# A change to a kernel

A Trainium2 kernel in raw Bass. Each change is traced through the code before it is run; then its result is given, and at the end why.

## The inputs

From the reference program:

~~~python
kernel_name = 'mk_perceiver_d1_seqx_r4_23d271'
~~~

The reference program's inputs, by name, type and shape:

~~~text
x: float32 [1, 128, 256]
ctx_1024: float32 [1, 12544, 256]
L0_xattn_Wq: float32 [256, 512]
L0_xattn_bq: float32 [512]
L0_xattn_Wk: float32 [256, 512]
L0_xattn_bk: float32 [512]
L0_xattn_Wv: float32 [256, 256]
L0_xattn_bv: float32 [256]
L0_xattn_Wo: float32 [256, 256]
L0_xattn_bo: float32 [256]
L0_xattn_pos_bias: float32 [1, 16, 1, 1]
L0_attn_W_in: float32 [256, 1024]
L0_attn_conv_w: float32 [512, 1, 4]
L0_attn_W_x: float32 [512, 32]
L0_attn_W_dt: float32 [16, 512]
L0_attn_b_dt: float32 [512]
L0_attn_W_Bp: float32 [16, 512]
L0_attn_D_param: float32 [512]
L0_attn_W_out: float32 [512, 256]
L0_ffn_k0: bool [512, 1024]
L0_ffn_k1: bool [1024, 1024]
L0_ffn_k2: bool [1024, 256]
L0_ffn_s0: float32 []
L0_ffn_s1: float32 []
L0_ffn_s2: float32 []
~~~

## The kernel

This version passes the check below. Parts that the changes do not touch are left out, as marked.

~~~python
import math
from contextlib import ExitStack
import concourse.bass as bass
from concourse import mybir
FP32 = mybir.dt.float32
BF16 = mybir.dt.bfloat16
F32R = mybir.dt.float32r
U8 = mybir.dt.uint8
I32 = mybir.dt.int32
ACT = mybir.ActivationFunctionType
ALU = mybir.AluOpType
AX = mybir.AxisListType
P = 128
D = 256
DK = D // P
H = 16
R = 32
DH = D // H
VW = DH + 1
VT = 128
TOPK = 32
S_LEN = 12544
TC = 7
TW = TC * P
HW = TW // 2
NT = S_LEN // TW
SUB = HW // 2
NSUB = TW // SUB
G = H * R // P
NPART = 3
RP = R * NPART
TURN_G = 2
C0 = 4
KRING = 7
QUAD = 32
NQ = P // QUAD
DI = 512
DS = 16
CI = DI // P
TAPS = 4
F1 = 1024
NEG = -3.0e38
EPS = 1e-5
LINKS = 11
FLAG_T = 9
def perceiver_block(nc, a, out):
    ctx = ExitStack()
    with ctx:
        def sb(name, shape, dt=FP32):
            return ctx.enter_context(nc.sbuf_tensor(name, shape, dt))
        def pb(name, shape):
            return ctx.enter_context(nc.psum_tensor(name, shape, FP32))
        def sem(name):
            return ctx.enter_context(nc.semaphore(name))
        key_rows = nc.dram_tensor("key_rows", (H * RP, S_LEN), BF16, kind="Internal").ap()
        key_parts = key_rows.rearrange("(n s) c -> n s c", s=NPART)
        qry_rows = nc.dram_tensor("qry_rows", (H * RP, 2, P), BF16, kind="Internal").ap()
        qry_again = nc.dram_tensor("qry_again", (H * R, 2, P), BF16, kind="Internal").ap()
        qry_parts = qry_rows.rearrange("(g p s) b q -> p g s b q", g=G, s=NPART)
        qry_fourth = qry_again.rearrange("(g p) b q -> p g b q", g=G)
        value_rows = nc.dram_tensor("value_rows", (H, P, NT * VT), FP32, kind="Internal").ap()
        def sb_below(name, shape, dt):
            with nc.sbuf_tensor(name, shape, dt) as tensor:
                return tensor
        ctx_split = sb_below("ctx_split", [P, 2, 2, DK, TW], F32R)
        scores2 = sb("scores", [P, 2, NT * TW])
        wkv_split = sb_below("wkv_split", [P, 2, DK * (G * P + D)], F32R)
        vhead = sb("vhead", [P, 2, NT, VT])
        outT = sb("outT", [P, H + 1, P])
        select = sb("select", [P, VW])
        kring = sb("kring", [P, KRING * TW], BF16)
        probs = sb("probs", [P, 4, TW])
        pt = sb("pt", [P, 2, TW])
        qstack = sb("qstack", [P, H, 2, P], BF16)
# ... lines 75 to 89 left out
        pos = sb("pos", [P, H])
        nbias = sb("nbias", [P, 2])
        thr = sb("thr", [P, 2])
        rowmax = sb("rowmax", [P, 2])
# ... lines 94 to 102 left out
        sc = sb("sc", [P, 3])
        sflat = scores2[:, :, :].rearrange("p a n -> p (a n)")
        at = [2 * 2 * DK * TW]
        def view(base, lo, n):
            return base[:, lo:lo + n]
        def place(n):
            v = view(sflat, at[0], n)
            at[0] += n
            return v
# ... lines 112 to 118 left out
        vtile = [v.rearrange("p (h n) -> p h n", h=H)[:, :, 0:TC * VW].rearrange("p h (c w) -> p h c w", c=TC)
                 for v in vfull]
        wkv = probs[:, :, :].rearrange("p a n -> p (a n)")[:, 0:DK * (G * P + D)]
        wk = wkv[:, 0:DK * G * P].rearrange("p (k n) -> p k n", k=DK)
        wv = wkv[:, DK * G * P:].rearrange("p (k n) -> p k n", k=DK)
# ... lines 124 to 136 left out
        def room(n):
            v = view(sflat, NT * TW + vt[0], n)
            vt[0] += n
            return v
# ... lines 141 to 147 left out
        z_sb, conv, conv2, u, e1, e2, dt, sp, absd, keep, hs, y, bp, ub, sz = [c4() for _ in range(15)]
        xp = room(P)
        FT = F1 // P
        FB = FT // 2
# ... lines 152 to 177 left out
        psH = (psO, psM)
        assert NT % 4 == 2 and KRING * 2 == NT
        s_bq = sem("query_bias_and_pos_in")
        s_ld = sem("last_stage_parameters_in")
# ... lines 182 to 200 left out
        s_qs = sem("q_stack_loaded")
        s_tp = sem("ctx_transposed")
        s_ch = sem("ctxT_high_ready")
        s_ct = sem("ctxT_ready")
# ... lines 205 to 208 left out
        s_k3 = sem("key_part3_ready")
        s_kw = [sem(f"key_rows_written{g}") for g in range(G)]
        s_vm = sem("values_projected")
        s_v = sem("values_ready")
        s_kin = [sem(f"key_tile_in{i}") for i in range(KRING)]
        s_mm = sem("scores_in_psum")
        s_cp = sem("scores_in_sbuf")
        s_exp = sem("exp_ready")
        s_msf = sem("masked_first_chunks")
        s_msk = sem("masked_ready")
        s_t1 = sem("probs_transposed")
        s_e0 = sem("pt_ready")
        s_pv = sem("weighted_sum_added")
# ... lines 222 to 236 left out
        T = {n: sem(n) for n in (
# ... lines 238 to 244 left out
        KW = 16 * NPART
        SMALL = 11
        def flat(v):
            return v.rearrange("p c n -> p (c n)")
        def slot(par, t):
            return (t + 2 * par) % 4
        def turned(hB, t):
            return psAf if isinstance(hB, int) and hB >= H - 2 and t % 2 else psTf
        def xc_bank(c):
            return psA[c // 2][:, c % 2, 0:P]
        def scalar_tail(act):
            def wait(n):
                act.wait_ge(T[n], 1)
            def f(dst, src, func, done, **kw):
                nc.scalar.activation(dst, src, func, **kw).then_inc(T[done], 1)
# ... lines 260 to 265 left out
            for c in range(CI):
                act.wait_ge(T["xc_done"], c + 1)
                f(xpad[:, c, TAPS:], xc_bank(c), ACT.Copy, "xpad_ready")
            for j in range(2):
                act.wait_ge(T["conv_ready"], 2 * (j + 1))
                f(flat(e1[:, 2 * j:2 * j + 2, :]), flat(conv[:, 2 * j:2 * j + 2, :]), ACT.Exp, "u_exp", scale=-1.0)
            wait("z_done")
            f(flat(z_sb), psT[:, 0, :], ACT.Copy, "z_taken")
            wait("z_taken")
            f(flat(e2), flat(z_sb), ACT.Exp, "z_exp", scale=-1.0)
            wait("abs_ready")
            f(flat(sp), flat(absd), ACT.Exp, "dt_exp", scale=-1.0)
            wait("dt_exp")
            f(flat(sp), flat(sp), ACT.Ln, "dt_ln", bias=ones[:, :])
            wait("var2")
            f(rstd[:, 0:1], mv[:, 1:2], ACT.Sqrt, "std2")
            wait("x2n_turned")
            f(flat(x2nT), psM[:, 0:D], ACT.Copy, "x2nT_ready")
        def add_column_tiles(heads):
            for h in heads:
                last = nc.tensor.matmul(psA[0][:, 0, h * VW:(h + 1) * VW], outT[:, h + 1, :], select[:, :],
                                        start=True, stop=True)
            return last
        def tensor_tail(pe):
            def turn_rows(src, ready, done):
                pe.wait_ge(*ready)
                for k in range(DK):
                    last = nc.tensor.transpose(psM[:, k * P:(k + 1) * P], src[:, k * P:(k + 1) * P], ident[:, :])
                last.then_inc(T[done], 1)
# ... lines 295 to 331 left out
            def products(w, parts, ps, fts, ks, rows):
                for ft in fts:
                    for k in ks:
                        for i in range(3):
                            last = nc.tensor.matmul(ps[:, ft // FB, (ft % FB) * P:(ft % FB + 1) * P],
                                                    w[:, k, ft * P:(ft + 1) * P], parts[i][:, k * P:(k + 1) * P],
                                                    start=(ft % FB == 0 and k == 0 and i == 0),
                                                    stop=(ft % FB == FB - 1 and k == rows - 1 and i == 2))
                return last
# ... lines 341 to 356 left out
        def vector_tail(dve):
            cnt = [0]
            def link(ins):
                cnt[0] += 1
                ins.then_inc(s_dv, 1)
                dve.wait_ge(s_dv, cnt[0])
            def each(make, chunks=range(CI)):
                for c in chunks:
                    cnt[0] += 1
                    make(c).then_inc(s_dv, 1)
                dve.wait_ge(s_dv, cnt[0])
            V = nc.vector
            def norm(src, dst, var, std, ready):
                link(V.bn_stats(stats[:, :], src))
                link(V.bn_aggr(mv[:, :], stats[:, :]))
                V.tensor_scalar(mv[:, 1:2], mv[:, 1:2], EPS, None, ALU.add).then_inc(T[var], 1)
                dve.wait_ge(T[std], 1)
                link(V.reciprocal(rstd[:, 1:2], rstd[:, 0:1]))
                V.tensor_scalar(dst, src, mv[:, 0:1], rstd[:, 1:2], ALU.subtract, ALU.mult).then_inc(T[ready], 1)
# ... lines 376 to 392 left out
                for j in range(1, TAPS):
                    src, dst = (conv2, conv) if j % 2 else (conv, conv2)
                    if j < TAPS - 1:
                        each(lambda c: V.scalar_tensor_tensor(out=dst[:, c, :], in0=xpad[:, c, 1 + j:1 + j + P],
                                                              scalar=cw[:, c, j:j + 1], in1=src[:, c, :], op0=ALU.mult,
                                                              op1=ALU.add), pair)
                for c in pair:
                    V.scalar_tensor_tensor(out=conv[:, c, :], in0=xpad[:, c, TAPS:TAPS + P], scalar=cw[:, c, TAPS - 1:TAPS],
                                           in1=conv2[:, c, :], op0=ALU.mult, op1=ALU.add).then_inc(T["conv_ready"], 1)
            for j in range(2):
                e1j, cj, uj = [flat(v[:, 2 * j:2 * j + 2, :]) for v in (e1, conv, u)]
                dve.wait_ge(T["u_exp"], j + 1)
                link(V.tensor_scalar(e1j, e1j, 1.0, None, ALU.add))
                link(V.reciprocal(e1j, e1j))
                V.tensor_tensor(out=uj, in0=cj, in1=e1j, op=ALU.mult).then_inc(T["u_ready"], 1)
            dve.wait_ge(T["low_rank_done"], 1)
            V.tensor_copy(xp[0:2 * DS, :], psM[0:2 * DS, 0:P]).then_inc(T["xp_ready"], 1)
            dve.wait_ge(T["z_exp"], 1)
            link(V.tensor_scalar(flat(e2), flat(e2), 1.0, None, ALU.add))
            half = [flat(e2[:, 2 * j:2 * j + 2, :]) for j in range(2)]
            link(V.reciprocal(half[0], half[0]))
            dve.wait_ge(T["dt_done"], 1)
            each(lambda c: V.tensor_scalar(dt[:, c, :], psT[:, 1, c * P:(c + 1) * P], bdt[:, c:c + 1], None, ALU.add))
            link(V.tensor_scalar(flat(e1), flat(dt), -1.0, None, ALU.mult))
            V.tensor_tensor(out=flat(absd), in0=flat(dt), in1=flat(e1), op=ALU.max).then_inc(T["abs_ready"], 1)
            dve.wait_ge(T["bp_done"], 1)
            dve.wait_ge(T["u_ready"], 2)
            link(V.tensor_tensor(out=flat(ub), in0=psT[:, 0, :], in1=flat(u), op=ALU.mult))
            link(V.reciprocal(half[1], half[1]))
            link(V.tensor_tensor(out=flat(sz), in0=flat(z_sb), in1=flat(e2), op=ALU.mult))
            dve.wait_ge(T["dt_ln"], 1)
            link(V.scalar_tensor_tensor(out=flat(dt), in0=flat(dt), scalar=0.0, in1=flat(sp), op0=ALU.max,
                                        op1=ALU.add))
            link(V.tensor_scalar(flat(dt), flat(dt), 1e-4, 1.0, ALU.max, ALU.min))
            link(V.tensor_scalar(flat(keep), flat(dt), -1.0, 1.0, ALU.mult, ALU.add))
            for pair in (range(0, 2), range(2, 4)):
                each(lambda c: V.tensor_tensor_scan(hs[:, c, :], keep[:, c, :], ub[:, c, :], 0.0, ALU.mult, ALU.add), pair)
                each(lambda c: V.scalar_tensor_tensor(out=y[:, c, :], in0=u[:, c, :], scalar=dpar[:, c:c + 1],
                                                      in1=hs[:, c, :], op0=ALU.mult, op1=ALU.add), pair)
                yj, szj = [flat(v[:, pair[0]:pair[0] + 2, :]) for v in (y, sz)]
                V.tensor_tensor(out=yj, in0=yj, in1=szj, op=ALU.mult).then_inc(T["y_ready"], 1)
            dve.wait_ge(T["mix_done"], 1)
            link(V.tensor_tensor(out=x2, in0=psO[:, 0:D], in1=x1, op=ALU.add))
            norm(x2, x2n, "var2", "std2", "x2n_ready")
            def parts(src, cols, dst, done):
                p1, p2, p3 = [d[:, cols] for d in dst]
                r = frest[:, cols]
                link(V.tensor_copy(p1, src))
                link(V.tensor_tensor(out=r, in0=src, in1=p1, op=ALU.subtract))
                link(V.tensor_copy(p2, r))
                V.tensor_tensor(out=p3, in0=r, in1=p2, op=ALU.subtract).then_inc(T[done], 1)
            dve.wait_ge(T["x2nT_ready"], 1)
            parts(flat(x2nT), slice(0, D), hp[0], "in_parts")
            for i, (ps, ready, done) in enumerate(((psA[0], "ffn0_done", "h0_parts"), (psA[1], "ffn1_done", "h1_parts"))):
                for b in range(2):
                    cols = slice(b * FB * P, (b + 1) * FB * P)
                    dve.wait_ge(T[ready], b + 1)
                    link(V.tensor_scalar(f32h[i][:, cols], ps[:, b, :], sc[:, i:i + 1], 0.0, ALU.mult, ALU.max))
                    parts(f32h[i][:, cols], cols, hp[i + 1], done)
            dve.wait_ge(T["ffn2_done"], 1)
            V.scalar_tensor_tensor(out=fin, in0=psO[:, 0:D], scalar=sc[:, 2:3], in1=x2, op0=ALU.mult,
                                   op1=ALU.add).then_inc(T["output"], 1)
        @block.sync
        def _(sp):
            def load_ctx(t, i):
                src = a["ctx_1024"][0][bass.ds(t * TW, TW), :] if not isinstance(t, int) \
                    else a["ctx_1024"][0][t * TW:(t + 1) * TW, :]
                sp.dma_start(ctx_sb[i], src.rearrange("(c p) d -> p c d", p=P)).then_inc(s_ctx[i], 16)
            def weights(dst, name, done):
                sp.dma_start(dst, a[name].rearrange("(k p) n -> p k n", p=P)).then_inc(done, 16)
            load_ctx(0, 0)
            weights(wk, "L0_xattn_Wk", s_wload)
            weights(wv, "L0_xattn_Wv", s_wload)
            sp.dma_start(x0[:, :], a["x"][0]).then_inc(s_x0, 16)
            load_ctx(1, 1)
            weights(wq, "L0_xattn_Wq", s_wq)
            def key_writes(t):
                for g in range(G):
                    u = G * t + g
                    cols = bass.ds(t * TW, TW)
                    rows = slice(g * P, (g + 1) * P)
                    sp.wait_ge(s_k1, u + 1)
                    sp.dma_start(key_parts[rows, 0, cols], part1[g]).then_inc(s_kw[g], 16)
                    sp.wait_ge(s_k2, u + 1)
                    sp.dma_start(key_parts[rows, 1, cols], part2[g]).then_inc(s_kw[g], 16)
                    sp.wait_ge(s_k3, u + 1)
                    sp.dma_start(key_parts[rows, 2, cols], part3[g]).then_inc(s_kw[g], 16)
            def value_writes(t, i):
                sp.wait_ge(s_v, TC * (t + 1))
                sp.dma_start(value_rows[:, :, bass.ds(t * VT, VT)].rearrange("h p n -> p h n"),
                             vfull[i].rearrange("p (h n) -> p h n", h=H)).then_inc(s_vw[i], 16)
            for t in range(2):
                sp.wait_ge(s_tp, 2 * (t + 1))
                load_ctx(t + 2, t)
                key_writes(t)
                value_writes(t, t)
            sp.wait_ge(s_qp, 6)
            for n in range(NPART):
                sp.dma_start(qry_parts[:, :, n, :, :], qstage[:, n]).then_inc(s_qw, 16)
            sp.dma_start(qry_fourth, qstage[:, NPART]).then_inc(s_qw, 16)
            with sp.Fori(1, NT // 2 - 1) as i:
                for j in range(2):
                    sp.wait_ge(s_tp, 2 * (2 * i + j + 1))
                    load_ctx(2 * i + j + 2, j)
                    key_writes(2 * i + j)
                    value_writes(2 * i + j, j)
            sp.wait_ge(s_qw, 16 * (NPART + 1))
            sp.dma_start(qstack[0:RP, :, :, :], qry_rows.rearrange("(h p) b q -> p h b q", p=RP)).then_inc(s_qs, 16)
            sp.dma_start(qstack[RP:P, :, :, :], qry_again.rearrange("(h p) b q -> p h b q", p=R)).then_inc(s_qs, 16)
            def stream(h, t):
                cols = slice(t * TW, (t + 1) * TW)
                slot = slice((t % KRING) * TW, (t % KRING + 1) * TW)
                sp.dma_start(kring[0:RP, slot], key_rows[bass.ds(h * RP, RP), cols]).then_inc(s_kin[t % KRING], 16)
                sp.dma_start(kring[RP:P, slot], key_parts[bass.ds(h * R, R), 0, cols]).then_inc(s_kin[t % KRING], 16)
            for t in range(NT - 2, NT):
                key_writes(t)
                value_writes(t, t % 2)
                if t == NT - 2:
                    sp.wait_ge(s_kw[0], KW * (NT - 2))
                    for n in range(KRING):
                        stream(0, n)
            sp.wait_ge(s_kw[0], KW * NT)
            for t in range(KRING, NT):
                sp.wait_ge(s_mm, t - KRING + 1)
                stream(0, t)
            for g in range(1, G):
                sp.wait_ge(s_kw[g], KW * NT)
            with sp.Fori(1, H) as h:
                for t in range(NT):
                    sp.wait_ge(s_mm, h * NT + (t - KRING + 1))
                    stream(h, t)
            def bcast(dst, src, n):
                sp.dma_start(dst, src.rearrange("(o n) -> o n", o=1).broadcast_to([P, n])).then_inc(s_ld, 16)
            def cols(dst, src):
                sp.dma_start(dst, src.rearrange("(g p) -> p g", p=P), allow_slow_non_contiguous=True)\
                    .then_inc(s_ld, 16)
            bcast(bo_bc[:, :], a["L0_xattn_bo"], D)
            sp.dma_start(wo[:, :, :], a["L0_xattn_Wo"].rearrange("(k p) n -> p k n", p=P)).then_inc(s_ld, 16)
            sp.dma_start(cw[:, :, :], a["L0_attn_conv_w"].rearrange("(c p) o k -> p c (o k)", p=P)).then_inc(s_ld, 16)
            sp.dma_start(wx[:, :, :], a["L0_attn_W_x"].rearrange("(c p) n -> p c n", p=P)).then_inc(s_ld, 16)
            sp.wait_ge(s_one, 4)
            sp.dma_start(wlow[0:DS, 0, :], a["L0_attn_W_dt"]).then_inc(s_ld, 16)
            sp.dma_start(wlow[DS:2 * DS, 1, :], a["L0_attn_W_Bp"]).then_inc(s_ld, 16)
            cols(bdt[:, :], a["L0_attn_b_dt"])
            cols(dpar[:, :], a["L0_attn_D_param"])
            for i in range(3):
                bcast(sc[:, i:i + 1], a[f"L0_ffn_s{i}"], 1)
            sp.wait_ge(s_mm, H * NT)
            sp.dma_start(w_in, a["L0_attn_W_in"].rearrange("(k p) n -> p k n", p=P)).then_inc(s_w3, 16)
            sp.dma_start(w_out, a["L0_attn_W_out"].rearrange("(k p) n -> p k n", p=P)).then_inc(s_w3, 16)
            sp.wait_ge(s_msk, (H - 2) * NT + W8T)
            for k, lo, rows, n in (("L0_ffn_k0", 0, K0R, F1), ("L0_ffn_k1", o1, K1R, F1), ("L0_ffn_k2", o2, K2R, D)):
                sp.dma_start(w8[:, lo:lo + rows * n].rearrange("p (k n) -> p k n", k=rows),
                             a[k].rearrange("(k p) n -> p k n", p=P)).then_inc(s_w8, 16)
            sp.wait_ge(T["output"], 1)
            sp.dma_start(out[0], fin).then_inc(s_out, 16)
            sp.wait_ge(s_out, 16)
        @block.gpsimd
        def _(pool):
            nc.gpsimd.memset(ident[:, :], 0.0).then_inc(s_id, 1)
            nc.gpsimd.memset(ones[:, :], 1.0).then_inc(s_one, 1)
            pool.wait_ge(s_id, 1)
            nc.gpsimd.affine_select(out=ident[:, :], in_=ident[:, :], compare_op=ALU.not_equal, fill=1.0, base=0,
                                    pattern=[[-1, P]], channel_multiplier=1).then_inc(s_id, 1)
            for i in range(2):
                nc.gpsimd.memset(vfull[i], 1.0).then_inc(s_one, 1)
            nc.gpsimd.memset(wlow[:, :, :], 0.0).then_inc(s_one, 1)
            def third_part(t, g):
                pool.wait_ge(s_k2, G * t + g + 1)
                if not (isinstance(t, int) and t == 0):
                    pool.wait_ge(s_kw[g], KW * t)
                nc.gpsimd.tensor_tensor(out=part3[g], in0=rest[g % 2], in1=part2[g],
                                        op=ALU.subtract).then_inc(s_k3, 1)
            for g in range(G):
                third_part(0, g)
            with pool.Fori(1, NT) as t:
                for g in range(G):
                    third_part(t, g)
            for i in range(2):
                pool.wait_ge(s_vw[i], 16 * NT // 2)
            for i in range(2):
                pool.dma_start(vhead[:, i, :, :].rearrange("p t n -> p (t n)"), value_rows[i]).then_inc(s_vin[i], 16)
            with pool.Fori(0, (H - 2) // 2) as i:
                for j in range(2):
                    pool.wait_ge(s_pv, (2 * i + j + 1) * NT + 2)
                    pool.dma_start(vhead[:, j, :, :].rearrange("p t n -> p (t n)"),
                                   value_rows[bass.ds(2 * i + j + 2, 1)].rearrange("o p n -> (o p) n"))\
                        .then_inc(s_vin[j], 16)
            pool.wait_ge(s_w8, 48)
            pool.wait_ge(s_msk, (H - 1) * NT)
            for j in range(2):
                nc.gpsimd.tensor_scalar(w0x[:, j * b1:(j + 1) * b1], w8[:, j * b1:(j + 1) * b1], 1.0, 0.0, ALU.mult,
                                        ALU.add).then_inc(s_wx, 1)
            pool.wait_ge(s_wx, 2)
            nc.gpsimd.tensor_tensor(out=wb[:, 0:b1], in0=w0x[:, 0:b1], in1=w0x[:, b1:2 * b1],
                                    op=ALU.subtract).then_inc(s_wb, 1)
            for dst, lo, n in ((b1, o1, o2 - o1), (b2, o2, K2R * D)):
                nc.gpsimd.tensor_scalar(wb[:, dst:dst + n], w8[:, lo:lo + n], 2.0, -1.0, ALU.mult,
                                        ALU.add).then_inc(s_wb, 1)
        @block.scalar
        def _(act):
            def bcast(dst, src, n, done):
                act.dma_start(dst, src.rearrange("(o n) -> o n", o=1).broadcast_to([P, n])).then_inc(done, 16)
            def cols(dst, src, done):
                act.dma_start(dst, src.rearrange("(g p) -> p g", p=P), allow_slow_non_contiguous=True)\
                    .then_inc(done, 16)
            cols(bk[:, :], a["L0_xattn_bk"], s_bkv)
            bcast(bv_bc, a["L0_xattn_bv"], D, s_bkv)
            cols(bq[:, :], a["L0_xattn_bq"], s_bq)
            bcast(pos[:, :], a["L0_xattn_pos_bias"].rearrange("a h b c -> (a h b c)"), H, s_bq)
            def take_ctxT(t, i, k):
                act.wait_ge(s_tp, 2 * t + k + 1)
                if k == 0:
                    act.wait_ge(s_vm, TC * t)
                nc.scalar.activation(ctxT_hi[i][:, k, :], psTf[:, 0:TW], ACT.Copy).then_inc(s_ch, 1)
            def take_part1(t, g):
                u = G * t + g
                act.wait_ge(s_kp, u + 1)
                if not (isinstance(t, int) and t == 0):
                    act.wait_ge(s_kw[g], KW * t)
                nc.scalar.activation(part1[g].rearrange("p (a n) -> p a n", a=2), psA[g % 2][:, :, 0:HW],
                                     ACT.Identity, bias=bk[:, g:g + 1]).then_inc(s_k1, 1)
            def take_part2(t, g):
                act.wait_ge(s_r, G * t + g + 3)
                nc.scalar.activation(part2[g], rest[g % 2], ACT.Copy).then_inc(s_k2, 1)
            def key_tile(t, i, more):
                if more:
                    take_ctxT(t + 1, 1 - i, 0)
                for g in range(G):
                    if more and g == TURN_G:
                        take_ctxT(t + 1, 1 - i, 1)
                    take_part1(t, g)
                    if g > 0:
                        take_part2(t, g - 1)
                take_part2(t, G - 1)
            take_ctxT(0, 0, 0)
            act.wait_ge(s_wload, 32)
            nc.scalar.activation(wkv_hi, wkv, ACT.Copy).then_inc(s_wh, 1)
            take_ctxT(0, 0, 1)
            act.wait_ge(s_bkv, 32)
            act.wait_ge(s_sv, 1)
            nc.scalar.activation(rstd[:, 0:1], mv[:, 1:2], ACT.Sqrt).then_inc(s_sq, 1)
            key_tile(0, 0, True)
            act.wait_ge(s_xt, 1)
            nc.scalar.activation(xnT[:, :, :], psM[:, 0:D].rearrange("p (k n) -> p k n", k=DK),
                                 ACT.Copy).then_inc(s_xc, 1)
            key_tile(1, 1, True)
            with act.Fori(1, NT // 2 - 1) as i:
                for j in range(2):
                    key_tile(2 * i + j, j, True)
            key_tile(NT - 2, 0, True)
            key_tile(NT - 1, 1, False)
            def copy_scores(hA, par, t):
                n = hA * NT + t
                act.wait_ge(s_mm, n + 1)
                if not (isinstance(hA, int) and hA < 2):
                    act.wait_ge(s_msk, n - 2 * NT + 1)
                elif t == 0 and par == 0:
                    act.wait_ge(s_v, TC * NT)
                elif par == 0 and (t + 1) * TW > rest_at and t * TW <= rest_at:
                    act.wait_ge(s_k3, G * NT)
                elif t == 0:
                    for g in range(G):
                        act.wait_ge(s_kw[g], KW * NT)
                    for i in range(2):
                        act.wait_ge(s_vw[i], 8 * NT)
                nc.scalar.activation(scores2[:, par, t * TW:(t + 1) * TW].rearrange("p (a n) -> p a n", a=2),
                                     psA[t % 2][:, :, 0:HW], ACT.Copy).then_inc(s_cp, 1)
            def exps(hB, par, t):
                m = hB * NT + t
                if t == 0:
                    act.wait_ge(s_thr, hB + 1)
                act.wait_ge(s_t1, m + 2)
                n = slot(par, t)
                nc.scalar.activation(probs[:, n:n + 2, :].rearrange("p a n -> p (a n)"),
                                     scores2[:, par, t * TW:(t + 2) * TW], ACT.Exp,
                                     bias=nbias[:, par:par + 1]).then_inc(s_exp, 2)
            def take_pt(hB, t):
                m = hB * NT + t
                act.wait_ge(s_pv, m + 1)
                act.wait_ge(s_t1, m + 5)
                nc.scalar.activation(pt[:, t % 2, :], turned(hB, t)[:, 0:TW], ACT.Copy).then_inc(s_e0, 1)
            def head(hB, hA, par, more=True):
                for t in range(NT):
                    if hB is not None and t % 2 == 1 and t + 1 < NT:
                        exps(hB, par, t + 1)
                    elif hB is not None and t % 2 == 1 and more:
                        exps(hB + 1, 1 - par, t + 1 - NT)
                    if hA is not None:
                        copy_scores(hA, par, t)
                    if hB is not None:
                        take_pt(hB, t)
            for par in range(2):
                head(None, par, par)
            exps(0, 0, 0)
            with act.Fori(0, H // 2 - 1) as i:
                for par in range(2):
                    head(2 * i + par, 2 * i + par + 2, par)
            head(H - 2, None, 0)
            head(H - 1, None, 1, more=False)
            scalar_tail(act)
        @block.tensor
        def _(pe):
            pe.sem_inc(s_vm, TC)
            pe.sem_inc(s_t1, 4)
            pe.sem_inc(s_pv, 2)
            pe.sem_inc(s_e0, 1)
            pe.sem_inc(s_oev, 1)
            pe.wait_ge(s_id, 2)
            def turn_queries():
                pe.wait_ge(s_xn, 1)
                pe.wait_ge(s_v, TC)
                for k in range(DK):
                    last = nc.tensor.transpose(psM[:, k * P:(k + 1) * P], xn[:, k * P:(k + 1) * P], ident[:, :])
                last.then_inc(s_xt, 1)
            def project_queries():
                pe.wait_ge(s_wq, 16)
                pe.wait_ge(s_v, TC + 2 * TURN_G)
                for g in range(G):
                    for k in range(DK):
                        last = nc.tensor.matmul(psO[:, g * P:(g + 1) * P], wq[:, k, g * P:(g + 1) * P], xnT[:, k, :],
                                                start=(k == 0), stop=(k == DK - 1))
                last.then_inc(s_qm, 1)
            def turn_ctx(t, i, k):
                if k == 0:
                    n = (t // 2 + 1) if isinstance(t, int) else None
                    pe.wait_ge(s_ctx[i], 16 * n if n is not None else 8 * (t - i) + 16)
                pe.wait_ge(s_ct, 2 * t + k)
                for c in range(TC):
                    last = nc.tensor.transpose(psTf[:, c * P:(c + 1) * P], ctx_sb[i][:, c, k * P:(k + 1) * P],
                                               ident[:, :])
                last.then_inc(s_tp, 1)
            def project_keys(t, i, g):
                if g == 0:
                    pe.wait_ge(s_ct, 2 * t + 2)
                pe.wait_ge(s_r, G * t + g + 1)
                for a_ in range(2):
                    for k in range(DK):
                        for n, (w, x) in enumerate(((wk_hi, ctxT_hi), (wk_hi, ctxT_lo), (wk_lo, ctxT_hi))):
                            last = nc.tensor.matmul(psA[g % 2][:, a_, 0:HW], w[:, k, g * P:(g + 1) * P],
                                                    x[i][:, k, a_ * HW:(a_ + 1) * HW],
                                                    start=(k == 0 and n == 0), stop=(k == DK - 1 and n == 2))
                last.then_inc(s_kp, 1)
            def project_values(t, i, chunks):
                for c in chunks:
                    w = TC * t + c
                    bank = (psO, psM)[c % 2]
                    if c == 0 and not (isinstance(w, int) and w == 0):
                        pe.wait_ge(s_v, w)
                    elif c > 1:
                        pe.wait_ge(s_v, w - 1)
                    for k in range(DK):
                        for n, (x, w) in enumerate(((ctxT_hi, wv_hi), (ctxT_hi, wv_lo), (ctxT_lo, wv_hi))):
                            last = nc.tensor.matmul(bank[:, 0:D], x[i][:, k, c * P:(c + 1) * P], w[:, k, :],
                                                    start=(k == 0 and n == 0), stop=(k == DK - 1 and n == 2))
                    last.then_inc(s_vm, 1)
            def key_tile(t, i, more):
                if more:
                    turn_ctx(t + 1, 1 - i, 0)
                for g in range(G):
                    if more and g == TURN_G:
                        turn_ctx(t + 1, 1 - i, 1)
                    if isinstance(t, int) and t == 1 and g == TURN_G:
                        project_queries()
                    project_keys(t, i, g)
                    if isinstance(t, int) and t == 1 and g == 0:
                        pe.wait_ge(s_xc, 1)
                    if isinstance(t, int) and t == 1 and g == TURN_G:
                        pe.wait_ge(s_qt, 1)
                    project_values(t, i, range(2 * g, min(2 * g + 2, TC)))
            turn_ctx(0, 0, 0)
            turn_ctx(0, 0, 1)
            pe.wait_ge(s_ws, 1)
            key_tile(0, 0, True)
            turn_queries()
            key_tile(1, 1, True)
            with pe.Fori(1, NT // 2 - 1) as i:
                for j in range(2):
                    key_tile(2 * i + j, j, True)
            key_tile(NT - 2, 0, True)
            key_tile(NT - 1, 1, False)
            def score_tile(hA, t):
                n = hA * NT + t
                pe.wait_ge(s_kin[t % KRING], 32 * (2 * hA + t // KRING + 1))
                if not (isinstance(hA, int) and n < 2):
                    pe.wait_ge(s_cp, n - 1)
                for a_ in range(2):
                    cols = kring[:, (t % KRING) * TW + a_ * HW:(t % KRING) * TW + (a_ + 1) * HW]
                    for b in range(2):
                        lhsT = qstack[:, hA, b, :] if isinstance(hA, int) else qstack[:, bass.ds(hA, 1), b, :]\
                            .rearrange("p o q -> p (o q)")
                        last = nc.tensor.matmul(psA[t % 2][:, a_, 0:HW], lhsT, cols, start=(b == 0), stop=(b == 1))
                last.then_inc(s_mm, 1)
            def turn(hB, hB_par, t):
                m = hB * NT + t
# ... lines 788 to 792 left out
                if halves and t == 1 and hB == H - 2:
                    pe.wait_ge(s_cp, H * NT)
                elif halves and m > (H - 2) * NT:
                    pe.wait_ge(s_e0, m)
                else:
                    pe.wait_ge(s_e0, m + 1)
                for c in range(TC):
                    if halves and c == C0:
                        pe.wait_ge(s_msk, m + 1)
                    last = nc.tensor.transpose(turned(hB, t)[:, c * P:(c + 1) * P], probs[:, slot(hB_par, t), c * P:(c + 1) * P],
                                               ident[:, :])
                last.then_inc(s_t1, 1)
            def weigh(hB, par, t):
                m = hB * NT + t
                pe.wait_ge(s_e0, m + 2)
                if t == 0:
                    pe.wait_ge(s_oev, hB + 1)
                    pe.wait_ge(s_vin[par], 16 * (hB + 2 - par) // 2 if isinstance(hB, int) else 8 * (hB + 2 - par))
                for c in range(TC):
                    q = c % NQ
                    last = nc.tensor.matmul(psH[par][QUAD * q:QUAD * q + VW, 0:P], vhead[:, par, t, c * VW:(c + 1) * VW],
                                            pt[:, t % 2, c * P:(c + 1) * P], start=(t == 0 and c < NQ),
                                            stop=(t == NT - 1 and c >= TC - NQ))
                last.then_inc(s_pv, 1)
            def sum_flags(hT, par):
                pe.wait_ge(s_fl, hT + 1)
                nc.tensor.matmul(psH[par][0:1, 2 * P:2 * P + 1], flag[:, 0:1], ones[:, :], start=True, stop=True)\
                    .then_inc(s_fs, 1)
            def head(hB, hA, hT, par, more=True):
                for t in range(NT):
                    if hB is not None:
                        turn(hB, par, t)
                    if hA is not None and t + 1 < NT:
                        score_tile(hA, t + 1)
                    elif hA is not None and more:
                        score_tile(hA + 1, 0)
                    if hB is not None and t > 0:
                        weigh(hB, par, t - 1)
                    if hA is None and hT is None and t == NT // 2:
                        pe.wait_ge(s_oev, H + 1)
                        pe.wait_ge(s_cp, H * NT)
                        add_column_tiles(range(H - 1))
                    if hT is not None and t == FLAG_T:
                        sum_flags(hT, 1 - par)
                if hB is not None:
                    weigh(hB, par, NT - 1)
            pe.wait_ge(s_v, TC * NT)
# ... lines 840 to 842 left out
            head(None, 1, 0, 1)
            with pe.Fori(0, H // 2 - 2) as i:
                for par in range(2):
                    head(2 * i + par, 2 * i + par + 2, 2 * i + par + 1, par)
            head(H - 4, H - 2, H - 3, 0)
            head(H - 3, H - 1, H - 2, 1, more=False)
            head(H - 2, None, H - 1, 0)
            head(H - 1, None, None, 1)
            tensor_tail(pe)
        @block.vector
        def _(dve):
            dve.sem_inc(s_r, 2)
            n_ln = [0]
            def link(ins):
                n_ln[0] += 1
                ins.then_inc(s_ln, 1)
                dve.wait_ge(s_ln, n_ln[0])
            def query_variance():
                dve.wait_ge(s_x0, 16)
                link(nc.vector.bn_stats(stats[:, :], x0[:, :]))
                link(nc.vector.bn_aggr(mv[:, :], stats[:, :]))
                nc.vector.tensor_scalar(mv[:, 1:2], mv[:, 1:2], EPS, None, ALU.add).then_inc(s_sv, 1)
            def query_norm():
                dve.wait_ge(s_sq, 1)
                link(nc.vector.reciprocal(rstd[:, 1:2], rstd[:, 0:1]))
                nc.vector.tensor_scalar(xn[:, :], x0[:, :], mv[:, 0:1], rstd[:, 1:2], ALU.subtract,
                                        ALU.mult).then_inc(s_xn, 1)
            def take_queries():
                dve.wait_ge(s_bq, 32)
                dve.wait_ge(s_qm, 1)
                for g in range(G):
                    link(nc.vector.tensor_scalar(qf[:, g * P:(g + 1) * P], psO[:, g * P:(g + 1) * P], bq[:, g:g + 1],
                                                 1.0 / math.sqrt(R), ALU.add, ALU.mult))
                dve.sem_inc(s_qt, 1)
            def query_parts():
                V = nc.vector
# ... lines 879 to 893 left out
            def take_low(t, i, k):
                dve.wait_ge(s_ch, 2 * t + k + 1)
                nc.vector.tensor_tensor(out=ctxT_lo[i][:, k, :], in0=psTf[:, 0:TW], in1=ctxT_hi[i][:, k, :],
                                        op=ALU.subtract).then_inc(s_ct, 1)
            def key_tile(t, i, more, between=None):
                if more:
                    take_low(t + 1, 1 - i, 0)
                for g in range(G):
                    if more and g == TURN_G:
                        take_low(t + 1, 1 - i, 1)
                    if g == TURN_G and between:
                        between()
                    u = G * t + g
                    dve.wait_ge(s_k1, u + 1)
                    if not (isinstance(t, int) and u < 2):
                        dve.wait_ge(s_k3, u - 1)
                    nc.vector.scalar_tensor_tensor(
                        out=rest[g % 2].rearrange("p (a n) -> p a n", a=2), in0=psA[g % 2][:, :, 0:HW],
                        scalar=bk[:, g:g + 1], in1=part1[g].rearrange("p (a n) -> p a n", a=2),
                        op0=ALU.add, op1=ALU.subtract).then_inc(s_r, 1)
                    for c in range(2 * g, min(2 * g + 2, TC)):
                        w = TC * t + c
                        dve.wait_ge(s_vm, w + 1 + TC)
                        if c == 0 and not (isinstance(t, int) and t < 2):
                            dve.wait_ge(s_vw[i], 8 * (t - i))
                        nc.vector.tensor_tensor(out=vtile[i][:, :, c, 0:DH],
# ... lines 920 to 932 left out
            query_parts()
            with dve.Fori(1, NT // 2 - 1) as i:
                for j in range(2):
                    key_tile(2 * i + j, j, True)
            key_tile(NT - 2, 0, True)
            key_tile(NT - 1, 1, False)
            def mask_first(hB, par, t):
                dve.wait_ge(s_exp, hB * NT + t + 1)
                n = slot(par, t)
                for lo, hi, done in ((0, C0 * P, s_msf), (C0 * P, TW, s_msk)):
                    nc.vector.scalar_tensor_tensor(
                        out=probs[:, n, lo:hi], in0=scores2[:, par, t * TW + lo:t * TW + hi], scalar=thr[:, par:par + 1],
                        in1=probs[:, n, lo:hi], op0=ALU.is_ge, op1=ALU.mult).then_inc(done, 1)
            def mask_pair(hB, par, t):
                n = slot(par, t)
                dve.wait_ge(s_exp, hB * NT + t + 2)
                both = probs[:, n:n + 2, :].rearrange("p a n -> p (a n)")
                nc.vector.scalar_tensor_tensor(out=both, in0=scores2[:, par, t * TW:(t + 2) * TW],
                                               scalar=thr[:, par:par + 1], in1=both, op0=ALU.is_ge,
                                               op1=ALU.mult).then_inc(s_msk, 2)
            def take_candidates(hA, par, first, count):
                for i in range(first, first + count):
                    if i == first or i % NSUB == 0:
                        dve.wait_ge(s_cp, hA * NT + i // NSUB + 1)
                        dve.nop(nofuse=True)
                    nc.vector.max(cand[:, par, 8 * i:8 * i + 8],
                                  scores2[:, par, i * SUB:(i + 1) * SUB]).then_inc(s_max, 1)
            def threshold_steps(hT, par):
                c = cand[:, par, :]
                step = [0]
                def done():
                    dve.wait_ge(s_lk, hT * LINKS + step[0])
                    dve.nop(nofuse=True)
                def count(ins):
                    step[0] += 1
                    ins.then_inc(s_lk, 1)
                def bound():
                    dve.wait_ge(s_max, (hT + 1) * NT * NSUB)
                    count(nc.vector.tensor_reduce(flag[:, 1:2], c.rearrange("p (s e) -> p s e", e=8)[:, :, 7:8]
                                                  .rearrange("p s e -> p (s e)"), AX.X, ALU.max))
                def largest(r):
                    done()
                    count(nc.vector.max(top[:, 8 * r:8 * r + 8], c))
                def remove(r):
                    done()
                    count(nc.vector.match_replace(c, top[:, 8 * r:8 * r + 8], c, NEG))
                def raise_flag():
                    dve.wait_ge(s_lk, hT * LINKS + step[0])
                    nc.vector.tensor_tensor(out=flag[:, 0:1], in0=flag[:, 1:2], in1=top[:, TOPK - 1:TOPK],
                                            op=ALU.is_ge).then_inc(s_fl, 1)
                def read_flag():
                    dve.wait_ge(s_fs, hT + 1)
                    nc.vector.tensor_copy(flag_i[:, :], psH[par][0:1, 2 * P:2 * P + 1]).then_inc(s_fi, 1)
                def finish():
                    dve.wait_ge(s_fi, hT + 1)
                    dve.nop(nofuse=True)
                    flagged = dve.value_load(flag_i[0:1, 0:1], min_val=0, max_val=P)
                    with dve.If(flagged > 0):
                        general_threshold(par)
                    pcol = pos[:, hT:hT + 1] if isinstance(hT, int) else pos[:, bass.ds(hT, 1)]
# ... lines 993 to 995 left out
                    assert step[0] == LINKS - 1, step[0]
                    nc.vector.tensor_tensor(out=nbias[:, par:par + 1], in0=pcol, in1=rowmax[:, 0:1],
                                            op=ALU.subtract).then_inc(s_lk, 1)
                    dve.wait_ge(s_lk, (hT + 1) * LINKS)
# ... lines 1000 to 1008 left out
            def general_threshold(par):
                cnt = [0]
                def chain(ins):
                    cnt[0] += 1
                    ins.then_inc(s_gen, 1)
                    dve.wait_ge(s_gen, cnt[0])
                def fold(src):
                    chain(nc.vector.tensor_copy(merge[:, TOPK:TOPK + SUB], src))
                    for r in range(TOPK // 8):
                        chain(nc.vector.max(top[:, 8 * r:8 * r + 8], merge[:, :]))
                        chain(nc.vector.match_replace(merge[:, :], top[:, 8 * r:8 * r + 8], merge[:, :], NEG))
                    chain(nc.vector.tensor_copy(merge[:, 0:TOPK], top[:, :]))
                    dve.sem_clear(s_gen)
                    cnt[0] = 0
                chain(nc.vector.memset(merge[:, 0:TOPK], NEG))
                dve.sem_clear(s_gen)
                cnt[0] = 0
                with dve.Fori(0, NT * NSUB) as i:
                    fold(scores2[:, par, bass.ds(i * SUB, SUB)])
            def take_output(hO, par):
                dve.wait_ge(s_pv, hO * NT + 2)
                dst = outT[:, hO, :] if isinstance(hO, int) else \
                    outT[:, bass.ds(hO, 1), :].rearrange("p o q -> p (o q)")
                nc.vector.tensor_copy(dst, psH[par][:, 0:P]).then_inc(s_oev, 1)
            def head(hB, hA, hT, par):
                plan = (0, 3, 3, 4, 3, 3, 4, 3, 3, 5, 5, 5, 5, 6) if hB is not None else (0,) + (NSUB,) * (NT - 1)
                assert sum(plan) == (NT - 1) * NSUB
                steps, read_flag, finish = threshold_steps(hT, 1 - par) if hT is not None else ([], None, None)
                for t in range(NT):
                    if hB is not None:
                        if hA is None:
                            mask_first(hB, par, t)
                        elif t % 2 == 0:
                            mask_pair(hB, par, t)
                        if t == 1:
                            take_output(hB, 1 - par)
                    if t > 0 and hA is not None:
                        take_candidates(hA, par, sum(plan[1:t]), plan[t])
                    elif t == 0 and hT is not None:
                        take_candidates(hT, 1 - par, (NT - 1) * NSUB, NSUB)
                    if t < len(steps):
                        steps[t]()
                    if hT is not None and t == FLAG_T + 1:
                        read_flag()
                    if hT is not None and t == FLAG_T + 2:
                        finish()
            head(None, 0, None, 0)
            head(None, 1, 0, 1)
            with dve.Fori(0, H // 2 - 1) as i:
                for par in range(2):
                    head(2 * i + par, 2 * i + par + 2, 2 * i + par + 1, par)
# ... lines 1060 to 1063 left out
def kernel(**inputs):
    import numpy as _np
    import concourse.bacc as _bacc
    from concourse import mybir as _mybir
    from concourse.bass_utils import run_bass_kernel_spmd as _run
    nc = _bacc.Bacc("TRN2", target_bir_lowering=False, num_devices=1)
    arrays, handles = {}, {}
    for name, value in inputs.items():
# ... lines 1072 to 1075 left out
        handles[name] = nc.dram_tensor(f"in_{name}", v.shape, _mybir.dt.from_np(v.dtype), kind="ExternalInput").ap()
    out = nc.dram_tensor("out_0", (1, P, D), _mybir.dt.float32, kind="ExternalOutput").ap()
# ... lines 1078 to 1081 left out
~~~

## The check

Each version is built for the chip and then run in the instruction-level simulator with its race detector on. The run must end, and the outputs must be finite and agree with the reference within bounds. A version can fail by a data race, a semaphore race, a deadlock, NaN or inf, wrong values, a read of memory that it has not written, or a refusal by the build. The simulator fills memory that was never written with NaN and refuses most reads of bytes that still belong to an earlier tile. The race detector takes semaphore waits and drains, with what follows from them, as order. Queue order serves between TensorE's matmuls and transposes, except in the row-tile case below; on another engine it does not order a compute instruction's write after an earlier compute instruction's read, whatever the distance. It also counts as data races, when nothing orders them, two engines on one PSUM bank and 32-partition quadrant, reads included; two matmuls from different row tiles of one tiling mode into one bank and quadrant; and two Pool instructions in which different Q7 cores both read or both write the same 16 partitions, the cores being counted from each operand's start partition. A wait on an engine's compute instruction covers its earlier compute instructions. Most reads of SBUF or PSUM bytes last written under another tensor's name are refused, padding included.

## Change 1, to the kernel above

~~~diff
--- before.py
+++ after.py
@@ -674,14 +674,14 @@
                 nc.scalar.activation(pt[:, t % 2, :], turned(hB, t)[:, 0:TW], ACT.Copy).then_inc(s_e0, 1)
             def head(hB, hA, par, more=True):
                 for t in range(NT):
-                    if hB is not None and t % 2 == 1 and t + 1 < NT:
-                        exps(hB, par, t + 1)
-                    elif hB is not None and t % 2 == 1 and more:
-                        exps(hB + 1, 1 - par, t + 1 - NT)
                     if hA is not None:
                         copy_scores(hA, par, t)
                     if hB is not None:
                         take_pt(hB, t)
+                    if hB is not None and t % 2 == 1 and t + 3 < NT:
+                        exps(hB, par, t + 3)
+                    elif hB is not None and t % 2 == 1 and more:
+                        exps(hB + 1, 1 - par, t + 3 - NT)
             for par in range(2):
                 head(None, par, par)
             exps(0, 0, 0)
~~~

### Trace

1. The single hunk is in the scalar engine's `head`.
 - `exps` moves from before `copy_scores` and `take_pt` to after them.
 - Its tile offset goes from t+1 to t+3, both within the head and for the next head.
 - It touches `probs` slots, reads of `scores2`, and the order of `s_exp`, `s_t1` and `s_thr` against `s_cp` and `s_e0`.
 - The prologue `exps(0, 0, 0)` is unchanged.

2. Tiles covered. NT = 12544/896 = 14.
 - Before, the prologue gave pair 0, t = 1..11 gave pairs 2..12, and t = 13 gave pair 0 of the next head.
 - After, t = 1,3,5,7,9 give pairs 4,6,8,10,12, t = 11 gives (hB+1, 0), and t = 13 gives (hB+1, 2).
 - Head 0 has the prologue pair 0 and then pair 4. Nothing computes `exps(0, 0, 2)`.
 - Heads 1 to 15 get pairs 0 and 2 from the preceding head.

3. Slot reuse under the longer lead: can `exps` overwrite a slot before it is turned?
 - For (0,4), slot = 0, and the wait is `act.wait_ge(s_t1, m + 2)` = 6. That is the initial 4 plus turns 0 and 1, the last users of slots 0 and 1.
 - For (1,0), m = 14 and slot(1,0) = 2. The wait is 16, so turns 0..11 are done, and tiles 10 and 11 were the users of slots 2 and 3.
 - For (1,2), slot = 0 and the wait is 18, so turns 12 and 13 are done.
 - The `s_t1` wait closes the reuse question.

4. Does placement after `take_pt` stall head 0?
 - At t = 0, `copy_scores(2,0,0)` needs `s_msk` 1. `mask_pair(0,0,0)` needs `s_exp` 2, which the prologue supplies.
 - At t = 1, `take_pt` needs `s_t1` 6, available after turns 0 and 1. Then pair 4 raises `s_exp` to 4.
 - At t = 2, the copy needs `s_msk` 3. `mask_pair(0,0,2)` waits for `s_exp` 4, which pair 4 has supplied although pair 2 was never formed. Execution continues.

5. What does that mask read?
 - slot(0,2) = 2, so it reads `probs[:, 2:4]`, elements 1792..3583.
 - The printed early use, `wkv`, covers DK*(G*P+D) = 2*768 = 1536 elements, below this range.
 - Other views may lie there, since some layout lines are left out. Whether these bytes are unwritten (NaN) or hold old finite data cannot be settled.
 - They are in any case not exponentials for head 0 tiles 2 and 3, so that head's weighted sum would be wrong.

6. Later pairs: can a mask run before its own exponentials?
 - For (0,4) the wait is 6. Counts go 2 (pair 0), 4 (pair 4), 6 (pair 6), so pair 4 is complete.
 - For (0,12) the wait is 14. Pair 12 brings the count to 12, and (1,0) gives 14.
 - Every mask now waits one pair later than its own data, so no early read follows.

7. Does (1,0), issued at t = 11, block on `s_thr` >= 2?
 - `finish` for head 1 is called at vector t = FLAG_T+2 = 11, before `mask_pair(0,0,12)`. Part of `finish` is left out; no verdict rests on it.
 - Vector t = 10 needs `s_exp` 12, supplied by scalar t = 9.
 - Candidates at t = 11 are i = 36..40, which need `s_cp` 2*14+11 = 39. `copy_scores(2,0,10)` supplies that before scalar t = 11.
 - Tensor `sum_flags` is at t = 9. No cycle shows here.
 - At t = 12 the copy needs `s_msk` 13. That mask needs `s_exp` 14, now present.

8. A middle trip, head 8:
 - On entry `s_exp` is 2 + 8*14 = 114. Full coverage through pairs 0 and 2 of head 8 would be 116, so the count is 2 behind it.
 - `mask_pair(8,0,0)` waits for 8*14+2 = 114 and passes. The lead hides the shortage.

9. The last heads use `mask_first` with wait `hB * NT + t + 1`.
 - For head 14, t = 2 the wait is 199. The count is 198 on entry and 200 after pair 4 at scalar t = 1. It passes.
 - For head 15, `more=False`, so only t = 1..9 issue `exps`.
 - Total increments are 2 (prologue) + 15*14 (heads 0..14) + 5*2 = 222.
 - `mask_first(15,1,12)` waits for 15*14+12+1 = 223, and nothing further increments `s_exp`.
 - Vector stops there. `s_msk` for tile 12 never comes, the final `take_pt` calls lack their turns, and the tail and `T["output"]` are never reached. The lines left out of `turn` cannot supply `s_exp` unless they increment it, and the printed scheme gives it to `exps` alone.

10. Weighing. The missing head 0 pair 2 has two effects. One is an early mask of stale or never-written `probs` slots 2 and 3, whose contents depend on unprinted layout and could surface as NaN or an unwritten read. The other is an `s_exp` total of 222 against a wait of 223, which no schedule can meet. Wrong values alone would be compared only after an ending that cannot occur. The printed lines carry the hang on every schedule, so the forecast is a deadlock, with the early slot read as the rival.

Verdict before the run: it deadlocks (chance of passing: 2 in 100).

### Result

The version read memory that it had not written, or went out of bounds.

~~~text
RuntimeError: Attempt to read data for sbuf tensor probs (id: 13) accessed memory that's uninitialized
~~~

## Trying a fix

Steps 2 and 5 found the fault: no line forms head 0 pair 2, so the mask admitted by pair 4's `s_exp` = 4 reads `probs` slots 2 and 3 unwritten, as the message names `probs` uninitialized. A repair can supply that pair in the prologue, also restoring the two counts missing in step 9.

~~~diff
--- before.py
+++ after.py
@@ -686,4 +686,5 @@
                 head(None, par, par)
             exps(0, 0, 0)
+            exps(0, 0, 2)
             with act.Fori(0, H // 2 - 1) as i:
                 for par in range(2):
~~~

The new call writes slots 2 and 3 before pair 4. Its `s_t1` wait is 4, which the tensor engine's initial increment meets, and the `s_thr` wait of pair 0 precedes it. The `s_exp` total becomes 4 + 15*14 + 10 = 224, above the last wait of 223. Slot reuse stays behind turns, and head 1's threshold at t = 11 has no cycle in the printed lines. Left-out layout and waits remain the risk. Chance of passing: 90 in 100.

The patched version passed the check.

The run confirms that forming pair 2 in the prologue removes the unwritten read and lets the run end; the patched version was not run on a chip. The patch cures the fault and gives up neither the `t + 3` look-ahead nor the new placement. The forecast's "above the last wait of 223" is false: by the printed `mask_first`, tile 13 of head 15 waits for 15*14 + 13 + 1 = 224, which the total of 224 meets exactly.

## Why change 1 failed

The rule, from the stated check, is that most reads of SBUF or PSUM need an earlier write, under the same tensor's name. By the code, `s_exp` counts tiles without naming them, so a count reached through a later pair admits a mask whose own pair is missing. In the original kernel, pair 2 came at t = 1 and supplied count 4, so count and tile agreed. A chip would be harmed too: by the code, head 0 would use leftover bytes as probabilities, and the final waits could not be met (not run).

The trace in hindsight. Steps 2, 4 and 5 found the missing pair, the count that lets the mask through, and the slots it reads. The wrong turn is the ranking in step 10. That "no schedule can meet" the wait of 223 is true, but "The printed lines carry the hang on every schedule" and the forecast of a deadlock are false for this check, whose run stops before that wait. In step 4, "Execution continues" holds for the waits alone, since the simulator refuses the read of the mask they admit. It weighed the hang only against wrong values compared at the end, and left the unwritten read as a "rival". That read stops the run where it occurs, at head 0 tile 2, while the hang comes at head 15 tile 12. Step 5 had the evidence: `[:, 0:DK * (G * P + D)]` ends at 1536, and slot 2 starts at 1792. Some layout lines are left out, but being first in order favoured the read.

Step 6 says "Every mask now waits one pair later than its own data". That is false for `mask_pair(0, 0, 0)`, which waits for exactly its own 2, and for `mask_pair(0, 0, 2)`, which has no data.

The shortage in step 9 recounts as real: 2 + 15*14 + 10 = 222 against 223 (no run reached it).

To carry over. When a producer's look-ahead grows, check that the prologue, or another call before the first use, covers every tile now skipped, since a cumulative semaphore can pass a consumer on a later tile's increment. If both an unwritten read and a final count shortage follow, rank them by where execution meets them.
